# A change to a kernel

A Trainium2 kernel in raw Bass. Each change is traced through the code before it is run; then its result is given, and at the end why.

## The inputs

From the reference program:

~~~python
kernel_name = 'mk_metaformer_d1_conv_nchw256_r2_3d605d'
~~~

The reference program's inputs, by name, type and shape:

~~~text
x: float32 [16, 128, 32, 32]
L0_conv_m1_Win: float32 [2048, 1024]
L0_conv_m1_convw: float32 [1024, 1, 4]
L0_conv_m1_convb: float32 [1024]
L0_conv_m1_Wx: float32 [68, 1024]
L0_conv_m1_Wdt: float32 [1024, 64]
L0_conv_m1_bdt: float32 [1024]
L0_conv_m1_Alog: float32 [1024, 2]
L0_conv_m1_D: float32 [1024]
L0_conv_m1_Wout: float32 [1024, 1024]
L0_conv_m2_Win: float32 [2048, 1024]
L0_conv_m2_convw: float32 [1024, 1, 4]
L0_conv_m2_convb: float32 [1024]
L0_conv_m2_Wx: float32 [68, 1024]
L0_conv_m2_Wdt: float32 [1024, 64]
L0_conv_m2_bdt: float32 [1024]
L0_conv_m2_Alog: float32 [1024, 2]
L0_conv_m2_D: float32 [1024]
L0_conv_m2_Wout: float32 [1024, 1024]
L0_conv_ln1_g: float32 [1024]
L0_conv_ln1_b: float32 [1024]
L0_conv_ln2_g: float32 [1024]
L0_conv_ln2_b: float32 [1024]
L0_conv_W_mid: float32 [128, 128]
L0_conv_W_spa: float32 [1024, 1024]
L0_conv_b_spa: float32 [1024]
L0_conv_W_res: float32 [128, 128]
L0_ffn_W_gat: float32 [128, 16]
L0_ffn_att_src: float32 [4, 4]
L0_ffn_att_dst: float32 [4, 4]
L0_ffn_b_gat: float32 [16]
L0_ffn_ln_gamma: float32 [16]
L0_ffn_ln_beta: float32 [16]
L0_ffn_W1: float32 [4, 128, 256]
L0_ffn_b1: float32 [4, 256]
L0_ffn_W2: float32 [4, 256, 128]
L0_ffn_b2: float32 [4, 128]
L0_ffn_edge_index: int32 [2, 524288]
~~~

## The kernel

This version passes the check below. Parts that the changes do not touch are left out, as marked.

~~~python
from contextlib import ExitStack
import concourse.bass as bass
from concourse import mybir
ALU = mybir.AluOpType
ACT = mybir.ActivationFunctionType
AX = mybir.AxisListType
F32 = mybir.dt.float32
BF16 = mybir.dt.bfloat16
I32 = mybir.dt.int32
P = 128
LOG_P = 7
B, C, S = 16, 128, 1024
# ... lines 13 to 16 left out
QW = 512
# ... lines 18 to 22 left out
BINS = M // P
HEADS, EXP = 4, 4
# ... lines 25 to 38 left out
FR = 64
LOG_FR = 6
LOG_2FR = 7
FD = 48
LOG_GROUP = 5
THIRD = 21846
WIDE = 2 * FR
# ... lines 46 to 48 left out
SUMS = HEADS * (EXP + 1)
OUTS = SUMS + HEADS
class Chain:
    def __init__(self, eng, sem, base=0):
        self.eng, self.sem, self.base, self.n = eng, sem, base, 0
# ... lines 54 to 66 left out
    def end(self, per):
        assert self.n == per, (self.n, per)
def sort_plan():
    plan = []
    for k in range(1, LOG_E + 1):
        if k >= LOG_F:
            plan.append((FLIP, LOG_F - 1, k - LOG_F))
        if k > LOG_F:
            plan.append((TURN, LOG_F - 1, 0))
            plan += [(UP, LOG_F - 1, b) for b in range(k - LOG_F - 1, -1, -1)]
            plan += [(UP, LOG_F - 1 if b < LOG_F - 1 else b - 1, b) for b in range(LOG_F - 1, LOG_P - 1, -1)]
            plan.append((TURN, LOG_F - 1, 0))
        for b in range((LOG_P if k > LOG_F else k) - 1, -1, -1):
            plan.append((BOTH, k, b) if k < LOG_F else (UP, LOG_F - 1 if b < LOG_F - 1 else b - 1, b))
    return plan
def sides(keys, s, b, half):
    r = 1 << b
    if s > b:
        at = keys.rearrange("p (n s m b r) -> p n s m b r", s=2, m=1 << (s - b - 1), b=2, r=r)
        return [at[:, :, half, :, x, :] for x in range(2)]
    at = keys.rearrange("p (b s r) -> p b s r", b=2, s=2)
    return [at[:, x, half, :] for x in range(2)]
# ... lines 89 to 92 left out
UNITS = 6
HEAD = 8
# ... lines 95 to 98 left out
STEPS = TOK_AT + B + 2
PRE_TICKS = (2,) * 4 + (4, 5) * 6
EARLY_TICKS = (4,) * 15
TICKS = 3
PACKETS = 7
# ... lines 104 to 109 stand in the diff
NO_NODE = 1 << 30
PADS = -(-FIRST_LAST // P)
NQ_ALL = B * S // QW
SLOTS = 7
AHEAD = 8
# ... lines 115 to 120 left out
def sort_places(plan):
    stages, groups = {}, {}
    tick, turn, last = 0, 0, None
    places = [(b - B, q) for b in range(B) for q in range(PRE_TICKS[b])]
    firsts = []
    for t in range(STEPS):
        firsts.append(len(places))
        places += [(t, q) for q in range(EARLY_TICKS[t] if t < len(EARLY_TICKS) else TICKS)]
    for n, (kind, _, _) in enumerate(plan):
        if kind == TURN:
            t, q = last
            first = PACKETS * (t + 1) + TURN_LAG[min(q, TICKS - 1)]
            for g in range(KF // QW):
                groups[divmod(first + g, PACKETS)] = (turn, g)
            turn += 1
            tick = firsts[t + 2] + (1 if q >= TICKS - 1 else 0)
        elif kind == FLIP:
            stages.setdefault(last, []).append(n)
        else:
            last = places[tick]
# ... lines 141 to 143 left out
def unit_chunks(t, y):
    s, d = divmod(t - OUT_AT, KC)
    at = UNITS * d + UNITS // 3 * y
    return [4 * KC * s + u for u in range(at, at + UNITS // 3) if u < 4 * KC and 0 <= s < NI]
def program(nc, a, stop=99):
# ... lines 149 to 151 left out
    def sem(name):
        return ctx.enter_context(nc.semaphore(name))
# ... lines 154 to 156 left out
    with ctx:
        stage = ctx.enter_context(ExitStack())
        def sb(name, shape, dt, where=None):
            return (where or ctx).enter_context(nc.sbuf_tensor(name, shape, dt))
        def ps(name, shape, dt, where=None):
            return (where or ctx).enter_context(nc.psum_tensor(name, shape, dt))
        sorted_d, first_d, len_d, sums_d, r_d, sz_d, xt_d, v_d, tab_d = (
            scr[k] for k in ("sorted", "first", "len", "sums", "r", "sz", "xt", "v", "tab"))
        s_passed = sem("s_passed")
        def wait_apart(eng, *waits):
            for sem_, n in waits:
                eng.wait_ge(sem_, n)
            eng.sem_inc(s_passed, 1)
# ... lines 170 to 178 stand in the diff
        key_at = sb("key_at", [P, 1], I32)
        b_at = sb("b_at", [P, 1], I32)
        big = sb("big", [P, 3 * KC * QW], F32)
        tok_t = sb("tokens", [P, B, S], F32)
        tokens = tok_t[:].rearrange("p b n -> p (b n)")
# ... lines 184 to 187 left out
        edge_k = big[:, 6 * FR:7 * FR].bitcast(I32)
        back = big[:, 7 * FR:8 * FR]
        one_f = big[:, 8 * FR:8 * FR + WIDE]
        at = 8 * FR + WIDE
        n_start, lo_cap, bin_f, n_edge, next_lo = (big[:, at + n:at + n + 1] for n in range(5))
# ... lines 193 to 199 stand in the diff
            drop = work[:, 5 * WIDE + 1:6 * WIDE + 2]
            n_drop = merge_k[0]
            edge_f = work[:, 6 * WIDE + 2:6 * WIDE + 2 + FR]
            node_i = work[:, 3 * WIDE:3 * WIDE + FR].bitcast(I32)
            loop_k = work[:, 3 * WIDE + FR:4 * WIDE].bitcast(I32)
            node_x = work[:, 0:FR + 1].bitcast(I32)
            edge_i = work[:, WIDE:WIDE + FR].bitcast(I32)
            v.tensor_copy(lo_at[:, y], next_lo)
            v.memset(half_k[:, WIDE:WIDE + 1], 0)
# ... lines 209 to 213 left out
            for to, op in ((merge_k[0][:, 0:FR], ALU.min), (merge_k[0][:, FR:WIDE], ALU.max)):
                last = v.scalar_tensor_tensor(out=to, in0=edge_k.bitcast(F32), scalar=cap,
# ... lines 216 to 223 left out
            merged = kept[:, 0].bitcast(I32)
            odd, next_one = (merge_k[n][:].bitcast(I32) for n in range(2))
            ck(v.tensor_scalar(half_k[:, 0:WIDE], merged, KEY_LAST, None, ALU.logical_shift_right))
            v.tensor_scalar(odd, half_k[:, 0:WIDE], 1, None, ALU.bitwise_and)
            ck(v.scalar_tensor_tensor(out=next_one, in0=half_k[:, 0:WIDE], scalar=1.0, in1=half_k[:, 1:WIDE + 1],
                                      op0=ALU.add, op1=ALU.is_equal))
            ck(v.tensor_tensor(drop[:, 1:WIDE + 1], next_one, odd, ALU.is_gt))
            yield
            ck(v.tensor_tensor_scan(n_drop[:], one_f, drop[:, 0:WIDE], 0.0, ALU.mult, ALU.add))
# ... lines 233 to 235 left out
            for b in range(LOG_FR):
                d = 1 << b
                ck(v.tensor_scalar(hop_k, kept_i[:, 1], b, 1, ALU.logical_shift_right, ALU.bitwise_and), wait_apart)
                ck(v.copy_predicated(kept[:, :, 0:WIDE - d], hop_k[:, d:WIDE].unsqueeze(1)
                                     .to_broadcast([P, 2, WIDE - d]), kept[:, :, d:WIDE]))
                yield
            merged = kept_i[:, 0, 0:FR]
            v.tensor_scalar(src_at[:, y], merged, M - 1, None, ALU.bitwise_and)
            v.tensor_scalar(node_x[:, 0:1], next_lo, float((KEY_BIAS >> KEY_DST) - 1), None, ALU.add)
            v.tensor_scalar(node_x[:, 1:FR + 1], merged, KEY_DST, None, ALU.logical_shift_right)
            ck(v.tensor_scalar(edge_i, merged, LOG_M, 1, ALU.logical_shift_right, ALU.bitwise_and))
            yield
            if width < FR:
                v.memset(starts[:, y, width:FR], 0.0)
            v.tensor_tensor(starts[:, y, 0:width], node_x[:, 1:width + 1], node_x[:, 0:width], ALU.subtract)
            ck(v.tensor_copy(edge_f[:], edge_i))
            v.tensor_scalar(dummy[:, y], edge_f[:], BIG, -BIG, ALU.mult, ALU.add)
            v.tensor_reduce(n_start, starts[:, y, 0:width], AX.X, ALU.add)
            ck(v.tensor_reduce(n_edge, edge_f[:, 0:width], AX.X, ALU.add))
            v.tensor_copy(n_start_i[:, y], n_start)
            v.tensor_tensor(next_lo, next_lo, n_start, ALU.add)
            ck(v.tensor_tensor(row_pos[:], row_pos[:], n_edge, ALU.add))
            ck(v.tensor_copy(key_at[:], row_pos[:]))
            v.sem_inc(s_idx, 1)
            yield
        s_key = sem("s_key")
        s_idx = sem("s_idx")
        s_const = sem("s_const")
        x_in = a["x"].rearrange("b c h w -> b c (h w)")
        plan = sort_plan()
        stages, groups = sort_places(plan)
        turns = [n for n, step in enumerate(plan) if step[0] == TURN]
        done_at = [0]
        for kind, _, _ in plan:
            done_at.append(done_at[-1] + {UP: 4, BOTH: 4, FLIP: 2, TURN: 0}[kind])
        def keys_in(n):
            return sum(1 for kind, _, _ in plan[:n] if kind != FLIP) % 2
        def half_done(n, half):
            kind, s, _ = plan[n - 1]
            return done_at[n - 1] + (done_at[n] - done_at[n - 1]) // 2 * (half + 1) if s == LOG_F - 1 else done_at[n]
        with ExitStack() as st, nc.Block() as block:
            w = [{k: a[f"m{m}_{k}"] for k in ("WinT", "convw", "convb", "WxT", "WdtT", "bdt", "Alog", "D", "WoutT")}
# ... lines 278 to 409 left out
            def dt_use(j, b=None):
                s, jj = divmod(j, KC)
                per = KC + 1 + 2 * NST
                return per * s + (1 if jj == 0 else 1 + 2 * NST + jj) if b is None else per * s + (2 + b if b >= 0 else 0)
# ... lines 414 to 426 left out
            first_hop = big[:, big_at:big_at + WIDE].bitcast(I32)
# ... lines 428 to 444 left out
            def _(sp):
                def load_in(n):
                    if n < 2 * NJ:
# ... lines 448 to 451 left out
                        at = (j % KC) * P + z * S
                        sp.dma_start(w_in[:, n % WIN], w[layer(j // KC)]["WinT"].rearrange("(k p) n -> p k n", p=P)
                                     [:, :, at:at + P]).then_inc(s_win[n % WIN], 16)
# ... lines 455 to 461 left out
                def load_dt(j):
                    if 0 <= j < NJ:
                        if j >= 2:
                            sp.wait_ge(s_dtm, dt_use(j - 2) + 1)
                        at = (j % KC) * P
                        sp.dma_start(w_dt[:, j % 2], w[layer(j // KC)]["WdtT"][:, at:at + P]).then_inc(s_wdt[j % 2], 16)
                def load_x(m):
                    sp.dma_start(w_x[:], w[m]["WxT"].rearrange("(k p) n -> p k n", p=P)).then_inc(s_wx, 16)
                def load_ln(m):
                    for to, name in ((ln_g, "g"), (ln_b, "b")):
                        sp.dma_start(to, a[f"ln{m + 1}_{name}"].rearrange("(o n) -> o n", o=1).partition_broadcast(P)
# ... lines 473 to 533 left out
                for t in range(STEPS):
# ... lines 535 to 564 left out
                    if n is not None and n < B:
# ... lines 566 to 571 left out
                    elif n is not None and n < B + DIRECT:
# ... lines 573 to 575 left out
                    if n is not None:
# ... lines 577 to 579 left out
                        elif i >= 2:
# ... lines 581 to 587 left out
                    if t == SEARCH - 1:
# ... lines 589 to 591 left out
                        sp.dma_start(sorted_d[0:NE, :].rearrange("(p c) o -> p (c o)", p=P),
                                     last_keys.bitcast(I32)).then_inc(s_stored, 16)
                        sp.wait_ge(s_const, 3)
                        for n in range(PADS):
                            sp.dma_start(sorted_d[NE + n * P:NE + (n + 1) * P, :].rearrange("(o c) x -> o (c x)", o=1),
# ... lines 597 to 625 left out
            def _(g):
# ... lines 627 to 639 left out
                for x in range(3):
                    if x == 2:
                        g.wait_ge(s_rowi, 2)
                    g.indirect_dma_start(row_of[x].bitcast(I32), None,
                                         sorted_d[0:NE, :].rearrange("(r c) o -> r (c o)", c=KF),
                                         bass.IndirectOffsetOnAxis(ap=row_i[:, x:x + 1], axis=0)).then_inc(s_rows, 16)
# ... lines 646 to 661 left out
                for b in range(B):
                    if b == DIRECT:
                        g.wait_ge(s_oc, 4 * KC * (NI - 1))
                        g.wait_ge(s_at, 1)
                        g.indirect_dma_start(edge_k, None, sorted_d[:, :],
                                             bass.IndirectOffsetOnAxis(ap=key_at[:, 0:1], axis=0)).then_inc(s_key, 16)
# ... lines 668 to 688 left out
            def _(t_):
# ... lines 690 to 852 left out
            def _(s_):
# ... lines 854 to 1040 left out
            def _(v):
# ... lines 1042 to 1065 left out
                def sort_stage(n):
                    kind, s, b = plan[n]
                    x = keys_in(n)
                    for half in range(2):
                        if n and plan[n - 1][0] == TURN:
                            v.wait_ge(s_tev, turns.index(n - 1) * GB + GB // 2 * (half + 1))
                        elif n and plan[n - 1][1] == s:
                            v.wait_ge(s_cmp, done_at[n - 1] + (done_at[n] - done_at[n - 1]) // 2 * (half + 1))
                        elif not half:
# ... lines 1075 to 1141 left out
                def norm_second(n):
# ... lines 1143 to 1146 left out
                    v.tensor_scalar(sn, out_ps[:, 2 * (n % 2):2 * (n % 2) + 2].rearrange("p h n -> p (h n)"),
                                    mv[:, n % 2, 0:1], rstd[:, 0:1], ALU.subtract, ALU.mult).then_inc(s_ls, 1)
# ... lines 1149 to 1194 left out
                for n in range(8):
                    op = v.tensor_scalar(bit_i[:, n:n + 1], gray_i[:], n, 1, ALU.logical_shift_right, ALU.bitwise_and)
                ck(op)
                v.tensor_scalar(sign[:], bit_i[:], -2.0, 1.0, ALU.mult, ALU.add)
                ck(v.tensor_scalar(bin_key[:, 0:1], part_i[:], LOG_P + KEY_DST, None, ALU.logical_shift_left))
                v.tensor_scalar(gray_i[:], part_i[:], 1.0, None, ALU.add)
                ck(v.tensor_scalar(bin_key[:, 0:1], bin_key[:, 0:1], KEY_BIAS, None, ALU.bitwise_or))
                for n, x in ((1, part_i), (2, gray_i)):
                    v.tensor_scalar(bin_key[:, n:n + 1], x[:], LOG_P + KEY_LAST, LAST_KEY, ALU.logical_shift_left,
                                    ALU.bitwise_or)
                ck(v.tensor_scalar(bin_key[:, 3:4], gray_i[:], LOG_P + KEY_DST, KEY_BIAS, ALU.logical_shift_left,
# ... lines 1206 to 1209 left out
                first = keys[0][:]
                high = keys[1][:].bitcast(I32)
                v.wait_ge(s_edges, 32)
                ck(v.tensor_scalar(first, src_i, 0.0, float(M), ALU.is_lt, ALU.mult))
                v.tensor_scalar(high, dst_i, LOG_M, None, ALU.logical_shift_right)
                ck(v.tensor_tensor(first, src_i, first, ALU.add))
                v.tensor_scalar(dst_i, dst_i, M - 1, None, ALU.bitwise_and)
                ck(v.tensor_scalar(high, high, 1.0, None, ALU.min))
                ck(v.scalar_tensor_tensor(out=dst_i, in0=high, scalar=float(M), in1=dst_i, op0=ALU.mult, op1=ALU.max))
                v.scalar_tensor_tensor(out=high, in0=first, scalar=float(M - 1), in1=high, op0=ALU.is_ge, op1=ALU.max)
                ck(v.tensor_scalar(src_i, first, float(M - 1), 0.0, ALU.min, ALU.max))
                ck(v.tensor_scalar(first.bitcast(I32), dst_i, KEY_DST, KEY_BIAS | KEY_EDGE, ALU.logical_shift_left,
                                   ALU.bitwise_or))
                ck(v.tensor_tensor(first.bitcast(I32), first.bitcast(I32), src_i, ALU.bitwise_or))
                ck(v.tensor_scalar(dst_i, dst_i, KEY_LAST, LAST_KEY, ALU.logical_shift_left, ALU.bitwise_or))
                v.copy_predicated(first, high, dst_i.bitcast(F32)).then_inc(s_keys, 1)
# ... lines 1226 to 1234 left out
                first_merge = merge(v, Chain(v, s_early), 0, FR, first_work, first_hop)
                for t in range(STEPS):
                    if t == FIRST_MERGE:
                        v.wait_ge(s_key, 16)
# ... lines 1239 to 1268 left out
                    if t == SEARCH + 2:
                        v.wait_ge(s_rows, 32)
                        rows_before(0)
                        v.sem_inc(s_rowi, 1)
                        rows_before(1)
                    if t == SEARCH + 3:
                        v.wait_ge(s_rows, 48)
                        rows_before(2)
                        ck(v.scalar_tensor_tensor(out=ends_f[:], in0=row_f[:], scalar=float(KF), in1=n_in[:],
                                                  op0=ALU.mult, op1=ALU.add))
# ... lines 1279 to 1284 stand in the diff
                        v.wait_ge(s_lend, 48)
                        ends = len_row.rearrange("x o p -> x (o p)")
                        ck(v.tensor_tensor(len_f, ends[:, 2 * P:3 * P], ends[:, P:2 * P], ALU.subtract))
                        ck(v.tensor_reduce(b_over[:], len_f, AX.X, ALU.max))
                        ck(v.tensor_scalar(b_over[:], b_over[:], float(FR - 1 - FIRST_LAST), float(FR), ALU.add, ALU.max))
                        ck(v.tensor_copy(lists_i[:], b_over[:]))
                        ck(v.tensor_scalar(lists_i[:], lists_i[:], LOG_FR, None, ALU.logical_shift_right))
                        v.sem_inc(s_rnd, 1)
# ... lines 1293 to 1305 left out
        s_gc = sem("s_gc")
        s_last = sem("s_last")
        s_more = sem("s_more")
        s_list = sem("s_list")
        s_got = [sem("s_got0"), sem("s_got1")]
        s_mch = sem("s_mch")
# ... lines 1312 to 1317 stand in the diff
        s_packed = sem("s_packed")
        s_block = sem("s_block")
        s_app = sem("s_app")
        s_free = sem("s_free")
        s_turned = sem("s_turned")
# ... lines 1323 to 1337 left out
        at = 3 * EXP * QW
        found = tokens[:, at:at + BINS * OUTS].rearrange("p (n x) -> p n x", x=OUTS)
        at += BINS * OUTS
        rows_n = tokens[:, at:at + BINS * ROW].rearrange("p (n x) -> p n x", x=ROW)
        spare_ring = tokens[:, at:at + EXP * QW]
        at += BINS * ROW
        more_at = at
        more = tokens[:, at:at + BINS * SUMS].rearrange("p (n h e) -> p n h e", h=HEADS, e=EXP + 1)
        at += BINS * SUMS
        two = tokens[:, at:at + 2 * BINS * HEADS].rearrange("p (x n h) -> p x n h", x=2, h=HEADS)
        at += 2 * BINS * HEADS
        base = tokens[:, at:at + BINS * HEADS].rearrange("p (n h) -> p n h", h=HEADS)
        with ExitStack() as st, nc.Block() as block:
            F1 = FR + 1
            work = sb("work", [P, BINS // 8 * FR], F32, st)
            same = work[:].rearrange("p (n f) -> p n f", f=FR)
# ... lines 1354 to 1360 left out
            sum_cap = sb("sum_cap", [P, 1], F32, st)
            out_at = sb("out_at", [P, 2, 1], I32, st)
            b_first = sb("b_first", [P, FIRST_LAST + 1], I32, st)
# ... lines 1364 to 1373 left out
            hold0 = sb("hold0", [P, HEADS, F1], F32, st)
            hold1 = sb("hold1", [P, HEADS, F1], F32, st)
            a_dst = sb("a_dst", [P, HEADS, F1], F32, st)
            sink = sb("sink", [P, HEADS, F1], F32, st)
            logit = sb("logit", [P, HEADS, F1], F32, st)
            peak = sb("peak", [P, HEADS, F1], F32, st)
# ... lines 1380 to 1382 left out
            keep_ps = ps("keep_ps", [P, 3 * QW], F32, st)
            keep = keep_ps[:, 0:SUMS * F1].rearrange("p (h e f) -> p h e f", h=HEADS, e=EXP + 1)
            add = sb("add", [P, HEADS, EXP + 1, F1], F32, st)
            run = sb("run", [P, OUTS, F1], F32, st)
            dist_f = sb("dist_f", [P, FR], F32, st)
            dist = sb("dist", [P, FR], I32, st)
            hop_ps = ps("hop_ps", [P, QW], I32, st)
# ... lines 1390 to 1395 stand in the diff
            big_at += 2 * FR * OUTS
            w1 = big[:, big_at:big_at + EXP * D2].rearrange("p (e f) -> p e f", e=EXP)
            big_at += EXP * D2
            w2 = big[:, big_at:big_at + EXP * FH * P].rearrange("p (e f d) -> p e f d", e=EXP, f=FH)
            big_at += EXP * FH * P
# ... lines 1401 to 1410 left out
            hop_k = hop_ps[:, 0:WIDE]
            of_edge = [b_mark.bitcast(F32), keep_ps[:, SUMS * F1:SUMS * F1 + WIDE]]
            of_edge = [x.rearrange("p (h f) -> p h f", f=FR) for x in of_edge]
            list_w = run[:].rearrange("p x f -> p (x f)")[:, 0:FIRST_LAST].bitcast(I32)
            list_f = keep_ps[:, 0:FIRST_LAST + 1]
            list_i = list_f.bitcast(I32)
            def rounds(eng):
                return eng.value_load(rounds_i[0:1, 0:1], min_val=1, max_val=(NE + P + 2 * FD) // (2 * FD))
# ... lines 1419 to 1421 left out
            def _(sp):
# ... lines 1423 to 1449 left out
                for used in first_sems:
                    sp.sem_clear(used)
            @block.tensor
            def _(t):
# ... lines 1454 to 1464 left out
                for n in range(NQ_ALL * EXP):
# ... lines 1466 to 1469 left out
                    t.matmul(y_ps[:, n % 2], ident[0:1, 0:1].to_broadcast([1, P]),
                             b2[:, e, :].unsqueeze(1).to_broadcast([1, QW // P, P]), start=True, stop=False)
# ... lines 1472 to 1479 left out
            def _(g):
                g.iota(sum_cap[:], pattern=[[0, 1]], base=TR - FR, channel_multiplier=TR,
                       allow_small_or_imprecise_dtypes=True).then_inc(s_gc, 1)
                def load_keys():
                    g.indirect_dma_start(edge_k, None, sorted_d[:, :],
                                         bass.IndirectOffsetOnAxis(ap=key_at[:, 0:1], axis=0)).then_inc(s_key, 16)
                def load_first_last():
                    g.indirect_dma_start(b_first[:, 0:FIRST_LAST], None, sorted_d[:, :],
                                         bass.IndirectOffsetOnAxis(ap=b_at[:, 0:1], axis=0)).then_inc(s_last, 16)
# ... lines 1489 to 1494 stand in the diff
                                             bass.IndirectOffsetOnAxis(ap=src_at[:, y, t:t + 1], axis=0))\
                            .then_inc(s_got[y], 16)
                def append(y):
                    g.indirect_dma_start(sums_d[:, :], bass.IndirectOffsetOnAxis(ap=out_at[:, y, 0:1], axis=0),
                                         sums[:, y].rearrange("p f x -> p (f x)"), None).then_inc(s_app, 16)
                def prepare():
                    load_first_last()
                    g.iota(b_node[:], pattern=[[1, BINS]], base=0, channel_multiplier=BINS)
                    g.iota(list_w, pattern=[[1 << LOG_LIST, FIRST_LAST]], base=1 << LOG_LIST, channel_multiplier=0)
                    g.iota(place_f[:], pattern=[[1, BINS]], base=0, channel_multiplier=0,
                           allow_small_or_imprecise_dtypes=True).then_inc(s_gc, 1)
                def more_lists():
                    with g.Fori(0, lists(g)):
# ... lines 1508 to 1530 stand in the diff
                    pair(False)
                g.wait_ge(s_block, 1)
                append(1)
                wait_apart(g, (s_app, 32 * n + 32 * PAIRS + 16))
# ... lines 1535 to 1544 stand in the diff
                    for n in range(0, BINS, part):
                        mark = b_mark[:, n:n + part].bitcast(F32).unsqueeze(2).to_broadcast([P, part, FR])
                        ck(v.tensor_tensor(same[:], key, mark, ALU.is_equal))
                        ck(v.tensor_reduce(n_same[:, n:n + part], same[:], AX.X, ALU.add))
                    ck(v.tensor_tensor(n_last[:], n_last[:], n_same[:], ALU.add))
                def count_first(ck):
                    n_all = FIRST_LAST
                    node, bit, node_f, far_f, here, gone = (work[:, n * BINS:(n + 1) * BINS] for n in range(6))
                    word = [work[:, n * BINS:(n + 1) * BINS].bitcast(I32) for n in (6, 7)]
                    bit, far = bit.bitcast(I32), node.bitcast(I32)
                    gone = gone.bitcast(I32)
                    v.tensor_scalar(list_at[:], bin_f, float(LAST_KEY >> KEY_LAST), None, ALU.add)
                    v.memset(gone, NO_NODE)
                    ck(v.tensor_scalar(b_first[:, 0:n_all], b_first[:, 0:n_all], KEY_LAST, None, ALU.logical_shift_right))
                    v.memset(b_first[:, n_all:n_all + 1], BINS)
                    v.memset(list_f[:, 0:1], 0.0)
                    ck(v.tensor_scalar(b_first[:, 0:n_all], b_first[:, 0:n_all], list_at[:, 0:1], float(BINS), ALU.subtract,
                                       ALU.min))
                    ck(v.tensor_tensor(list_f[:, 1:n_all + 1], b_first[:, 1:n_all + 1], b_first[:, 0:n_all], ALU.is_equal))
                    v.tensor_scalar(b_first[:, 0:n_all], b_first[:, 0:n_all], NODE_AT, None, ALU.logical_shift_left)
                    ck(v.tensor_tensor_scan(list_f[:, 0:n_all], one_f[:, 0:1].to_broadcast([P, n_all]), list_f[:, 0:n_all], 0.0,
# ... lines 1566 to 1569 left out
                    v.tensor_scalar(n_nodes[:], n_nodes[:], -1.0, float(n_all), ALU.mult, ALU.add)
                    ck(v.tensor_tensor(list_w, list_w, b_first[:, 0:n_all], ALU.bitwise_or))
                    for b in range(LOG_LIST):
                        d = 1 << b
                        if d < n_all:
                            ck(v.tensor_scalar(list_i[:, 0:n_all], list_w, b, 1, ALU.logical_shift_right, ALU.bitwise_and))
                            ck(v.copy_predicated(list_w[:, 0:n_all - d], list_i[:, d:n_all], list_w[:, d:n_all]), wait_apart)
                    v.tensor_scalar(here, place_f[:], n_nodes[:, 0:1], None, ALU.is_lt)
                    ck(v.tensor_scalar(far, list_w[:, 0:BINS], NODE_AT, None, ALU.logical_shift_right))
                    ck(v.tensor_tensor(far_f, far, place_f[:], ALU.subtract))
                    ck(v.tensor_tensor(far, far_f, here, ALU.mult))
                    v.tensor_scalar(bit, here, -1.0, 1.0, ALU.mult, ALU.add)
                    ck(v.tensor_scalar(word[0], list_w[:, 0:BINS], NO_NODE - (1 << LOG_LIST), None, ALU.bitwise_and))
                    ck(v.tensor_tensor(word[0], word[0], far, ALU.bitwise_or))
                    ck(v.copy_predicated(word[0], bit, gone), wait_apart)
                    for n, b in enumerate(range(LOG_P - 1, -1, -1)):
# ... lines 1586 to 1588 left out
                        ck(v.tensor_scalar(bit, old, b, 1, ALU.logical_shift_right, ALU.bitwise_and))
                        ck(v.copy_predicated(new, bit, gone), wait_apart)
                        ck(v.copy_predicated(new[:, d:BINS], bit[:, 0:BINS - d], old[:, 0:BINS - d]), wait_apart)
                    last = word[LOG_P % 2]
                    v.tensor_scalar(far, last, NODE_AT, None, ALU.logical_shift_right)
                    ck(v.tensor_scalar(bit, last, LOG_LIST, (1 << LOG_LIST) - 1, ALU.logical_shift_right, ALU.bitwise_and))
                    ck(v.tensor_tensor(here, far, place_f[:], ALU.is_equal))
                    ck(v.tensor_tensor(node_f, here, bit, ALU.mult))
                    ck(v.tensor_tensor_scan(far_f, node_f, node_f, 0.0, ALU.max, ALU.max))
                    v.tensor_copy(n_last[:, 0:1], far_f[:, 0:1])
                    ck(v.tensor_tensor(n_last[:, 1:BINS], far_f[:, 1:BINS], far_f[:, 0:BINS - 1], ALU.subtract))
                def count_more():
                    with v.Fori(0, lists(v)) as i:
                        ck = Chain(v, s_list)
                        ck(v.tensor_scalar(b_pos[:], b_pos[:], float(FR), float(NE), ALU.add, ALU.min))
                        ck(v.tensor_copy(b_at[:], b_pos[:]))
                        v.sem_inc(s_more, 1)
                        v.wait_ge(s_last, 16 * i + 32)
                        count(ck, b_k[:])
                        v.sem_clear(s_list)
                def spread(x, n):
                    return x.unsqueeze(1).to_broadcast([P, n, FR])
                def compute(ck, y, n):
                    row = by_value
                    start = starts[:, y]
                    v.tensor_scalar(hold0[:, :, 1:F1], spread(start, HEADS), -1.0, 1.0, ALU.mult, ALU.add)
                    ck(v.tensor_scalar(follows[:], start, -1.0, 1.0, ALU.mult, ALU.add))
                    v.tensor_scalar(sink[:, :, 1:F1], spread(start, HEADS), -BIG, None, ALU.mult)
                    ck(v.tensor_tensor_scan(dist_f[:], one_f[:, 0:FR], follows[:], 0.0, ALU.mult, ALU.add))
                    ck(v.tensor_tensor(dist[:], dist_f[:], start, ALU.mult))
                    for b in range(LOG_FR):
                        d = 1 << b
                        ck(v.tensor_scalar(hop[:, b], dist[:], b, 1, ALU.logical_shift_right, ALU.bitwise_and), wait_apart)
                        if b + 1 < LOG_FR:
                            ck(v.copy_predicated(dist[:, 0:FR - d], hop[:, b, d:FR], dist[:, d:FR]))
                    old = first_n[:, :, 0:FR]
                    for b in range(LOG_FR - 1, -1, -1):
# ... lines 1626 to 1628 left out
                        ck(v.copy_predicated(new[:, :, d:FR], hop[:, b, d:FR].unsqueeze(1).to_broadcast([P, HEADS, FR - d]),
                                             old[:, :, 0:FR - d]))
                        old = new
                    for b in range(LOG_2FR):
                        last = v.tensor_scalar(hop_n[:, b:b + 1], n_start_i[:, y], b, 1, ALU.logical_shift_right,
                                               ALU.bitwise_and)
                    ck(v.tensor_tensor(hold1[:, :, 1:F1], old, spread(start, HEADS), ALU.mult))
                    ck(v.tensor_tensor(hold1[:, :, 1:F1], hold1[:, :, 1:F1], spread(dummy[:, y], HEADS), ALU.add))
                    ck(v.tensor_tensor_scan(flat(a_dst), flat(hold0), flat(hold1), 0.0, ALU.mult, ALU.add), wait_apart)
                    for b in range(LOG_2FR):
                        d = 1 << b
                        ck(v.copy_predicated(first_n[:, :, 0:WINDOW - d], hop_n[:, b:b + 1].unsqueeze(2)
                                             .to_broadcast([P, HEADS, WINDOW - d]), first_n[:, :, d:WINDOW]), wait_apart)
                    v.wait_ge(s_turned, 1)
                    v.sem_clear(s_turned)
                    ck(v.tensor_tensor(logit[:, :, 1:F1], row[:, H16:H16 + HEADS], a_dst[:, :, 1:F1], ALU.add))
                    ck(v.scalar_tensor_tensor(out=logit[:, :, 1:F1], in0=logit[:, :, 1:F1], scalar=0.2,
                                              in1=logit[:, :, 1:F1], op0=ALU.mult, op1=ALU.max))
                    ck(v.tensor_tensor_scan(flat(peak), flat(sink), flat(logit), 0.0, ALU.add, ALU.max))
                    v.tensor_tensor(under[:], logit[:, :, 1:F1], peak[:, :, 1:F1], ALU.subtract).then_inc(s_under, 1)
                    ck(v.tensor_tensor(fall[:], peak[:, :, 0:FR], peak[:, :, 1:F1], ALU.subtract))
                    v.scalar_tensor_tensor(out=fall[:], in0=fall[:], scalar=0.0, in1=sink[:, :, 1:F1], op0=ALU.min,
                                           op1=ALU.add).then_inc(s_fall, 1)
                    v.wait_ge(s_w, 1)
                    v.sem_clear(s_w)
                    for x, two_heads in enumerate(of_edge):
                        last = v.tensor_tensor(add[:, 2 * x:2 * x + 2, 0:EXP, 1:F1],
                                               row[:, x * H16 // 2:(x + 1) * H16 // 2]
                                               .rearrange("p (h e) f -> p h e f", e=EXP),
                                               two_heads.unsqueeze(2).to_broadcast([P, 2, EXP, FR]), ALU.mult)
                    ck(last)
                    v.sem_inc(s_added, 1)
                    v.wait_ge(s_fell, 1)
                    v.sem_clear(s_fell)
                    v.wait_ge(s_free, 1)
                    v.sem_clear(s_free)
                    v.tensor_copy(run[:, SUMS:OUTS, 0:FR], peak[:, :, 0:FR])
                    ck(v.tensor_tensor_scan(run[:, 0:SUMS].rearrange("p x f -> p (x f)"), keep_r.rearrange("p x f -> p (x f)"),
                                            add_r.rearrange("p x f -> p (x f)"), 0.0, ALU.mult, ALU.add),
                       wait_apart)
                    for b in range(LOG_FR):
                        d = 1 << b
                        ck(v.copy_predicated(run[:, :, 0:FR - d], hop[:, b, d:FR].unsqueeze(1)
                                             .to_broadcast([P, OUTS, FR - d]), run[:, :, d:FR]), wait_apart)
                    ck(v.tensor_scalar(out_at[:, y], lo_at[:, y], bin_f[:, 0:1], sum_cap[:, 0:1], ALU.add, ALU.min))
                    v.sem_inc(s_packed, 1)
                    v.tensor_copy(logit[:, :, 0:1], peak[:, :, n:n + 1])
                    v.tensor_copy(add_r[:, :, 0:1], run[:, 0:SUMS, n:n + 1])
                    ck(v.tensor_copy(hold1[:, :, 0:1], a_dst[:, :, n:n + 1]))
                for x in (hold0, a_dst, peak, logit, add, hold1, n_last):
# ... lines 1679 to 1690 stand in the diff
                ck(v.tensor_scalar(b_pos[:], b_pos[:], float(FIRST_LAST - FR), None, ALU.add))
                v.sem_clear(s_mch)
                def loop_rounds(ck):
                    v.wait_ge(s_remd, 32)
                    ck(v.tensor_reduce(slots_f[:], rem_row[:], AX.X, ALU.max))
                    ck(v.tensor_scalar(slots_f[:], slots_f[:], float(2 * FD), float(2 * FD), ALU.add, ALU.max))
                    ck(v.tensor_copy(slots_i[:], slots_f[:]))
                    ck(v.tensor_scalar(slots_i[:], slots_i[:], LOG_GROUP, None, ALU.logical_shift_right))
                    ck(v.tensor_scalar(slots_i[:], slots_i[:], THIRD, None, ALU.mult))
                    ck(v.tensor_scalar(rounds_i[:], slots_i[:], 16, None, ALU.logical_shift_right))
                    v.sem_inc(s_count, 1)
                def own_and_last(ck):
# ... lines 1703 to 1706 left out
                    v.tensor_scalar(base, n_last[:].unsqueeze(2).to_broadcast(nodes), 0.0, -BIG, ALU.is_equal, ALU.mult)
                    v.tensor_tensor(two[:, 0], to_dst, a_src, ALU.add)
                    ck(v.tensor_tensor(two[:, 1], to_dst, row_last[:, H16:H16 + HEADS].unsqueeze(1).to_broadcast(nodes),
# ... lines 1710 to 1713 left out
                    ck(v.tensor_tensor(two, two, base.unsqueeze(1).to_broadcast([P, 2, BINS, HEADS]), ALU.subtract))
                    v.sem_inc(s_pre, 1)
                    v.wait_ge(s_pre, 2)
                    v.tensor_tensor(more[:, :, :, 0:EXP], rows_n[:, :, 0:H16].rearrange("p n (h e) -> p n h e", e=EXP),
                                    two[:, 0].unsqueeze(3).to_broadcast(four), ALU.mult)
                    ck(v.tensor_tensor(two[:, 1], two[:, 1], n_last[:].unsqueeze(2).to_broadcast(nodes), ALU.mult))
                    v.tensor_tensor(more[:, :, :, EXP:EXP + 1].rearrange("p n h o -> p n (h o)"), two[:, 0], two[:, 1], ALU.add)
                    ck(v.tensor_tensor(of_last_n, of_last[:].unsqueeze(1).to_broadcast(four),
                                       two[:, 1].unsqueeze(3).to_broadcast(four), ALU.mult))
                    ck(v.tensor_tensor(more[:, :, :, 0:EXP], more[:, :, :, 0:EXP], of_last_n, ALU.add))
                def pair(r, first):
                    ck = Chain(v, s_mch)
                    for y in range(2):
                        if first:
                            turn = r + y + 1 == 2 * PAIRS
                            merged(ck, r + y + 1, 1 - y, FD if turn else FR)
                            if r + y + 2 == 2 * PAIRS:
                                ck(v.scalar_tensor_tensor(out=rem[:], in0=next_lo, scalar=-1.0, in1=lo_cap,
                                                          op0=ALU.mult, op1=ALU.add))
                                ck(v.tensor_tensor(rem[:], rem[:], end_at[:], ALU.add))
                                ck(v.tensor_tensor(rem[:], rem[:], row_pos[:], ALU.subtract))
                                v.sem_inc(s_rem, 1)
                            if r + y == 0:
# ... lines 1737 to 1742 stand in the diff
                                count_more()
# ... lines 1744 to 1757 stand in the diff
                def outcome(n):
                    if 0 <= n < NQ_ALL * EXP:
                        g, e = divmod(n, EXP)
                        if g >= SLOTS and not e:
                            s.wait_ge(s_yst[g % SLOTS], 16 * (g // SLOTS))
# ... lines 1763 to 1775 left out
                def pair(i, work=(), got_before=0):
                    for y in range(2):
                        mine = list(work[y]) if work else []
                        wait_apart(s, (s_got[y], 16 * FR * i + 16 * FR if work else 16 * FD * i + got_before))
                        s.activation(by_value, got[:, y, :, 0:H16 + HEADS].rearrange("p f x -> p x f"), ACT.Copy).then_inc(s_turned, 1)
                        for n in mine[0:1]:
                            expert(n)
                        s.wait_ge(s_under, 1)
                        s.sem_clear(s_under)
                        s.activation(of_edge[0], under[:, 0:2], ACT.Exp)
                        s.activation(of_edge[1], under[:, 2:4], ACT.Exp).then_inc(s_w, 1)
                        s.activation(add[:, :, EXP, 1:F1], under[:], ACT.Exp)
                        s.wait_ge(s_fall, 1)
                        s.sem_clear(s_fall)
                        s.wait_ge(s_added, 1)
                        s.sem_clear(s_added)
                        s.activation(keep[:, :, :, 1:F1], fall[:].unsqueeze(2).to_broadcast([P, HEADS, EXP + 1, FR]),
                                     ACT.Exp).then_inc(s_fell, 1)
                        for n in mine[1:3]:
                            expert(n)
                        s.wait_ge(s_packed, 1)
                        s.sem_clear(s_packed)
                        wait_apart(s, (s_app, 16 * (2 * i + y) + 16))
                        s.activation(sums[:, y], run[:, :, 0:FR].rearrange("p x f -> p f x"),
                                     ACT.Copy).then_inc(s_copied, 1)
                        s.wait_ge(s_copied, 1)
                        s.sem_clear(s_copied)
                        s.sem_inc(s_block, 1)
                        s.sem_inc(s_free, 1)
                        for n in mine[3:]:
                            expert(n)
                share = [NQ_ALL * EXP * r // (2 * PAIRS) for r in range(2 * PAIRS + 1)]
                for i in range(PAIRS):
                    pair(i, [range(share[r], share[r + 1]) for r in (2 * i, 2 * i + 1)])
                outcome(NQ_ALL * EXP - 1)
                s.wait_ge(s_count, 1)
                with s.Fori(0, rounds(s)) as i:
                    pair(i + PAIRS, (), 16 * FR * PAIRS + 16 * FD - 16 * FD * PAIRS)
# ... lines 1814 to 1831 left out
        with ExitStack() as st, nc.Block() as block:
# ... lines 1833 to 1846 left out
            total = found[:, :, 0:SUMS].rearrange("p n (h e) -> p n h e", e=EXP + 1)
            top = found[:, :, SUMS:OUTS]
# ... lines 1849 to 1871 left out
            def _(sp):
# ... lines 1873 to 1901 left out
            def _(t):
# ... lines 1903 to 1919 left out
            def _(s):
# ... lines 1921 to 1945 left out
            def _(v):
                ck = Chain(v, s_nch)
                def spread(x, n):
                    return x.unsqueeze(2).to_broadcast([P, BINS, n])
                def param(i):
                    return params[:, i, :].unsqueeze(1).to_broadcast(wide)
# ... lines 1952 to 1954 left out
                v.tensor_tensor(below[:, 0], top, many[:], ALU.subtract)
                v.tensor_tensor(below[:, 1], base, many[:], ALU.subtract).then_inc(s_lead, 1)
                for i in range(EXP):
                    v.memset(rank[:, :, i:i + 1], float(EXP - 1 - i))
# ... lines 1959 to 1964 left out
                v.tensor_tensor(total, total, below[:, 0].unsqueeze(3).to_broadcast(five), ALU.mult)
                ck(v.tensor_tensor(more, more, below[:, 1].unsqueeze(3).to_broadcast(five), ALU.mult))
# ... lines 1967 to 1970 left out
                ck(v.tensor_tensor(agg[:], total[:, :, :, 0:EXP],
                                   rec[:].unsqueeze(3).to_broadcast([P, BINS, HEADS, EXP]), ALU.mult))
# ... lines 1973 to 1975 left out
                v.tensor_tensor(agg_f, agg_f, spread(vec[0][:], H16), ALU.subtract).then_inc(s_cent, 1)
# ... lines 1977 to 1980 left out
                v.sem_inc(s_nv, 1)
# ... lines 1982 to 1987 left out
                ck(v.tensor_tensor(score[:], score[:], shift[:].unsqueeze(1).to_broadcast([P, BINS, EXP]), ALU.add))
                ck(v.tensor_reduce(vec[0][:], score[:], AX.X, ALU.max))
                ck(v.tensor_tensor(e_score[:], score[:], spread(vec[0][:], EXP), ALU.subtract))
                v.sem_inc(s_nv, 1)
                for d in range(1, EXP):
                    ck(v.tensor_tensor(beats[:, :, 0:EXP - d], score[:, :, 0:EXP - d], score[:, :, d:EXP], ALU.is_ge))
                    ck(v.tensor_tensor(rank[:, :, d:EXP], rank[:, :, d:EXP], beats[:, :, 0:EXP - d], ALU.add))
                    ck(v.tensor_tensor(rank[:, :, 0:EXP - d], rank[:, :, 0:EXP - d], beats[:, :, 0:EXP - d], ALU.subtract))
# ... lines 1996 to 2003 left out
                def fourths(q):
                    if q < NQ_ALL:
# ... lines 2006 to 2011 left out
                        v.tensor_tensor(fourth[:, q % 2].rearrange("p (c d) -> p c d", d=P), y[:, 3],
                                        g_tok[:, 3, j:j + CH].unsqueeze(2).to_broadcast([P, CH, P]),
# ... lines 2014 to 2034 left out
SCRATCH = (("sorted", (NE + PADS * P, 1), I32), ("first", (P, 1), F32), ("len", (3, P), F32),
# ... lines 2036 to 2069 left out
~~~

## The check

Each version is built for the chip and then run in the instruction-level simulator with its race detector on. The run must end, and the outputs must be finite and agree with the reference within bounds. A version can fail by a data race, a semaphore race, a deadlock, NaN or inf, wrong values, a read of memory that it has not written, or a refusal by the build. The simulator fills memory that was never written with NaN and refuses most reads of bytes that still belong to an earlier tile.

## Change 1, to the kernel above

~~~diff
--- before.py
+++ after.py
@@ -104,6 +104,8 @@
 TURN_LAG = (0, 2, 4)
 WIN, WOUT = 3, 4
 PAIRS = 8
+LIST = 2 * PAIRS * FR
+LIST_AT = 6 * WIDE + 2 + FR
 FIRST_LAST = 1152
 LOG_LIST = 11
 NODE_AT = 22
@@ -170,9 +172,11 @@
         ident = sb("ident", [P, P], F32)
         eps5 = sb("eps5", [P, 1], F32)
         eps6 = sb("eps6", [P, 1], F32)
-        places = sb("places", [P, 4], F32)
+        places = sb("places", [P, 8], F32)
         row_pos, b_pos, end_at = (places[:, n:n + 1] for n in range(3))
         b_over = places[0:1, 3:4]
+        list_from, list_shift = places[:, 4:5], places[:, 5:6]
+        list_from_i, list_shift_i = (places[:, n:n + 1].bitcast(I32) for n in (6, 7))
         bin_key = sb("bin_key", [P, 4], I32)
         rounds_i = sb("rounds_i", [1, 1], I32)
         lists_i = sb("lists_i", [1, 1], I32)
@@ -193,7 +197,7 @@
         lo_at = big[:, at + 5:at + 7].rearrange("p (y o) -> p y o", o=1)
         n_start_i = big[:, at + 7:at + 9].bitcast(I32).rearrange("p (y o) -> p y o", o=1)
         big_at = at + 16
-        def merge(v, ck, y, width, work, hop_k):
+        def merge(v, ck, y, width, work, hop_k, edge_k=edge_k):
             merge_k = [work[:, n * WIDE:(n + 1) * WIDE] for n in range(2)]
             kept = work[:, 2 * WIDE:4 * WIDE].rearrange("p (x f) -> p x f", x=2)
             half_k = work[:, 4 * WIDE:5 * WIDE + 1].bitcast(I32)
@@ -1279,6 +1283,8 @@
                         v.sem_inc(s_len, 1)
                         v.tensor_copy(row_pos[:], ends_f[:, 0:1])
                         ck(v.tensor_copy(b_pos[:], ends_f[:, 1:2]))
+                        v.tensor_copy(list_from[:], row_pos[:])
+                        v.tensor_copy(list_from_i[:], row_pos[:])
                         v.tensor_copy(key_at[:], row_pos[:]).then_inc(s_at, 1)
                         v.tensor_copy(b_at[:], b_pos[:])
                     if t == SEARCH + 6:
@@ -1312,6 +1318,8 @@
         s_fall = sem("s_fall")
         s_fell = sem("s_fell")
         s_zero = sem("s_zero")
+        s_all = sem("s_all")
+        s_counted = sem("s_counted")
         s_nw = sem("s_nw")
         s_w = sem("s_w")
         s_added = sem("s_added")
@@ -1390,6 +1398,8 @@
             hop = hop_ps[:, 0:LOG_FR * FR].rearrange("p (b f) -> p b f", f=FR)
             b_mark = hop_ps[:, LOG_FR * FR:QW]
             hop_n = keep_ps[:, SUMS * F1 + WIDE:SUMS * F1 + WIDE + LOG_2FR].bitcast(I32)
+            list_k = work[:, LIST_AT:LIST_AT + P].bitcast(I32)
+            list_bit = keep_ps[:, SUMS * F1 + WIDE + LOG_2FR:SUMS * F1 + WIDE + LOG_2FR + LOG_P].bitcast(I32)
             of_last_n = got.rearrange("p y f x -> p (y f x)")[:, 0:BINS * H16]\
                 .rearrange("p (n h e) -> p n h e", h=HEADS, e=EXP)
             sums = big[:, big_at:big_at + 2 * FR * OUTS].rearrange("p (y f x) -> p y f x", f=FR, x=OUTS)
@@ -1489,6 +1499,9 @@
                 def load_last():
                     g.indirect_dma_start(b_k[:], None, sorted_d[:, :],
                                          bass.IndirectOffsetOnAxis(ap=b_at[:, 0:1], axis=0)).then_inc(s_last, 16)
+                def load_list():
+                    g.indirect_dma_start(b_first[:, 0:LIST], None, sorted_d[:, :],
+                                         bass.IndirectOffsetOnAxis(ap=list_from_i, axis=0)).then_inc(s_all, 16)
                 def gather(y, n, first=0):
                     for t in range(first, n):
                         g.indirect_dma_start(got[:, y, t, :], None, tab_d[:, :],
@@ -1508,23 +1521,29 @@
                         g.wait_ge(s_more, 1)
                         g.sem_clear(s_more)
                         load_last()
-                def pair(first, begin=False):
+                def pair(first, begin=False, end=False):
                     for y in range(2):
                         g.wait_ge(s_idx, 1)
                         g.sem_clear(s_idx)
-                        load_keys()
+                        if begin and not y or end and y or not first:
+                            load_keys()
                         if begin and not y:
                             gather(y, HEAD)
                             prepare()
                             gather(y, FR, HEAD)
+                        elif begin:
+                            gather(y, HEAD)
                             more_lists()
+                            g.wait_ge(s_counted, 1)
+                            load_list()
+                            gather(y, FR, HEAD)
                         else:
                             gather(y, FR if first else FD)
                         g.wait_ge(s_block, 1)
                         g.sem_clear(s_block)
                         append(1 - y)
                 for i in range(PAIRS):
-                    pair(True, i == 0)
+                    pair(True, i == 0, i == PAIRS - 1)
                 g.wait_ge(s_count, 1)
                 n = rounds(g)
                 with g.Fori(0, n):
@@ -1535,10 +1554,34 @@
                 g.sem_inc(s_appended, 1)
             @block.vector
             def _(v):
-                def merged(ck, r, y, width):
-                    v.wait_ge(s_key, 16 * r + 16)
-                    for _ in merge(v, ck, y, width, work, hop_k):
-                        pass
+                def picked(ck, r):
+                    v.tensor_scalar(list_shift[:], row_pos[:], list_from[:, 0:1], float(P - 1 - FR * r), ALU.subtract,
+                                    ALU.add)
+                    at = FR * r - (P - 1)
+                    ck(v.tensor_copy(list_k[:, 0:P - 1], b_first[:, at:at + P - 1]))
+                    ck(v.tensor_scalar(list_shift_i[:], list_shift[:], 0.0, None, ALU.max))
+                    for b in range(LOG_P):
+                        last = v.tensor_scalar(list_bit[:, b:b + 1], list_shift_i[:], b, 1, ALU.logical_shift_right,
+                                               ALU.bitwise_and)
+                    ck(last, wait_apart)
+                    here = b_first[:, at:at + P - 1 + FR]
+                    for b in range(LOG_P - 1, -1, -1):
+                        d = 1 << b
+                        n = FR + d - 1
+                        ck(v.copy_predicated(list_k[:, 0:n], list_bit[:, b:b + 1].to_broadcast([P, n]), here[:, d:n + d]),
+                           wait_apart)
+                        here = list_k
+                def merged(ck, r, y, width, loads=None):
+                    if loads is None and 2 <= r < 2 * PAIRS:
+                        if r == 2:
+                            v.wait_ge(s_all, 16)
+                        picked(ck, r)
+                        for _ in merge(v, ck, y, width, work, hop_k, list_k[:, 0:FR]):
+                            pass
+                    else:
+                        v.wait_ge(s_key, loads if loads is not None else 32 if r == 1 else 48)
+                        for _ in merge(v, ck, y, width, work, hop_k):
+                            pass
                 def count(ck, keys):
                     part = BINS // 8
                     key = keys.bitcast(F32).unsqueeze(1).to_broadcast([P, part, FR])
@@ -1679,12 +1722,12 @@
                     v.memset(x[:], 0.0)
                 v.memset(sink[:], -BIG)
                 v.memset(run[:].rearrange("p x f -> p (x f)")[:, FIRST_LAST:OUTS * F1], 0.0).then_inc(s_zero, 1)
+                v.wait_ge(s_gc, 1)
+                v.tensor_copy(out_at[:, 1], sum_cap[:])
                 v.memset(sums[:, 1], 0.0).then_inc(s_block, 1)
                 v.memset(sums[:, 0], 0.0).then_inc(s_free, 1)
                 v.wait_ge(s_zero, 1)
-                v.wait_ge(s_gc, 1)
                 ck = Chain(v, s_mch)
-                v.tensor_copy(out_at[:, 1], sum_cap[:])
                 v.wait_ge(s_mw, 96)
                 v.memset(first_n[:, :, P:WINDOW], 0.0)
                 ck(v.tensor_copy(first_n[:, :, 0:P].rearrange("p h n -> p n h"), dst_n[:]))
@@ -1737,6 +1780,7 @@
                                 v.wait_ge(s_last, 16)
                                 v.wait_ge(s_gc, 2)
                                 count_first(ck)
+                                v.sem_inc(s_counted, 1)
                                 v.memset(keep_ps[:, 0:SUMS * F1], 0.0)
                                 ck(v.tensor_scalar(b_mark, b_node[:], KEY_LAST, LAST_KEY, ALU.logical_shift_left,
                                                    ALU.bitwise_or))
@@ -1744,14 +1788,14 @@
                             if turn:
                                 loop_rounds(ck)
                         else:
-                            merged(ck, r + y + 1, 1 - y, FD)
+                            merged(ck, 0, 1 - y, FD, r + 16 * y + 64)
                         compute(ck, y, FR if first else FD)
                     v.sem_clear(s_mch)
                 for i in range(PAIRS):
                     pair(2 * i, True)
                 v.wait_ge(s_count, 1)
                 with v.Fori(0, rounds(v)) as i:
-                    pair(2 * i + 2 * PAIRS, False)
+                    pair(32 * i, False)
                 own_and_last(Chain(v, s_mch))
             @block.scalar
             def _(s):
~~~

### Trace

1. Hunks in order.
 - Constants: LIST = 1024, LIST_AT = 6*128+2+64 = 834.
 - `places` grows from 4 to 8 columns, for `list_from`, `list_shift` and two int views.
 - `merge` takes `edge_k` as a parameter.
 - Block one stores `row_pos` in `list_from` and `list_from_i`.
 - New semaphores s_all and s_counted.
 - New views: `list_k` in `work`, `list_bit` in `keep_ps`.
 - gpsimd: `load_list` is added, `load_keys` becomes conditional, and `more_lists` moves from y=0 to y=1 of the first pair.
 - vector: `picked`, a new `merged`, the `out_at` copy moved ahead of the s_block increment, `s_counted` incremented after `count_first`, and new loop arguments.

2. Are the views inside their tensors? `work` has BINS//8*FR = 16*64 = 1024 columns, and `list_k` ends at 834+128 = 962. `edge_f`, the last printed scratch of `merge`, spans 6*WIDE+2 = 770 to 834, so it does not touch `list_k`. `list_bit` starts at 20*65+128+7 = 1435 and ends at 1442, below 1536. The bits lie in bank 2, beside `keep` and `of_edge[1]`. Scalar's writes there for the previous round precede s_fell, and `compute` waits on s_fell before the next `picked` runs. No collision follows.

3. Does the window hold the right keys? For r=2, at = 1; for r=15, at = 833 and the end is 833+127+64 = 1024 = LIST. The first hop, d=64, n=127, reads here[64:191], and `here` has 191 columns. The d=32 hop reads 32:127, and the last, d=1, n=64, reads 1:65. Every read lies in columns already set. The shift is 127 minus the non-edge entries consumed. A negative shift is clipped to 0. That needs at least 128 non-edge entries: either all 128 nodes of the row were empty, or the row is exhausted, and then later keys are beyond the row and capped. The cap's full line is left out, but the clip is consistent with it.

4. Is `ck(v.tensor_copy(list_k..., b_first...))` exact on int32 keys above 2^24? The Trainium skill's VectorE page offers the copy of bf16 data reinterpreted as INT32 as moving the same bytes, so a same-dtype copy keeps the key.

5. Who writes `b_first` for `picked`? `load_list` does, after `g.wait_ge(s_counted, 1)`, incremented after `count_first`, whose last operation is chained by `ck`. The reader at r=2 waits `s_all` for 16. `list_from_i` was written in block one. These bytes are ordered.

6. s_key counts. Block one gives 16. Pair 0, y=0 loads: 32, which r=1 waits for. Pair 7, y=1 loads after merge 15: 48, which r=16 waits for. In the loop each y loads: trip 0 gives 64 and 80, trip 1 gives 96 and 112. The waits are 32*i+64 and 32*i+80. They agree.

7. Does moving `more_lists` block anything? gpsimd reaches y=1 after `g.wait_ge(s_block, 1)`, met by the `sums[:, 1]` memset, and after merge 1's s_idx. Vector increments s_idx in merge 1 before it enters `count_more`, so gpsimd can answer s_more. There is no cycle. `append(1)` now comes before `more_lists` and reads `out_at[:, 1]`. The copy now stands in front of the memset that increments s_block, behind `v.wait_ge(s_gc, 1)`, on an in-order engine. That read is covered.

8. What did the removed s_key traffic order besides data? `merge` ends with `v.sem_inc(s_idx, 1)`. gpsimd does `g.wait_ge(s_idx, 1)` and then `g.sem_clear(s_idx)`. The value never counts past 1, so increment r+1 must come after the clear that consumed increment r. Before the change, merge r+1 waited for 16*(r+1)+16 on s_key, and that load was issued after exactly that clear.

9. First trips now. Merge 1 waits s_key 32, issued after clear 0: ordered. Merge 2 waits s_all 16, issued after clear 1: ordered. Merge 3 enters the `2 <= r < 2 * PAIRS` branch with r != 2, so `merged` waits on nothing from gpsimd.

10. Can `compute(1)`, standing between merge 2 and merge 3 on vector, supply the order? It waits s_turned, s_w, s_fell and s_free.
 - s_turned for round 1 follows scalar's wait on s_got[1], so only gathers of round 1, issued before clear 2.
 - s_under, s_w, s_fall and s_fell pass between vector and scalar only.
 - s_free comes from scalar's end of round 0, whose s_app wait was 16, the initial append.
 - Scalar's s_app wait for 32 comes after s_packed in round 1, and vector does not wait for its result before merge 3. Even append(0) itself precedes clear 2.

 On gpsimd, after the round 1 gathers: wait s_block, append(0), wait s_idx, clear 2. Nothing printed puts clear 2 before merge 3's increment.

11. Consequence: with gpsimd late, s_idx goes 1, then 2, and one clear removes both. The next gpsimd wait would then starve. With usual timing the clear comes early, but order still rests on time alone. A wait for 1 can be met while merge 3's increment is still pending, and that increment is concurrent with the clear.

12. A middle trip, r=8: merge 8 has only `compute(6)` before it, which shows the gathers of round 6, while clear 7 follows those gathers and an append. The gap is the same. The last, r=15, is the same; merge 16 is closed again by s_key 48. Among the hand-shakes that remain, s_block is kept ordered by scalar's s_app waits, and s_free by s_packed. Only s_idx has lost its return path.

13. The lines of `merge` left out (209 to 213, 216 to 223, 233 to 235) could in principle hold a wait, but the same function runs in block one, and nothing printed suggests one on gpsimd. Data, bounds and values appear sound. The fault met first is merge 3's increment of s_idx against gpsimd's wait and clear. It exists on every schedule as a missing order, while a hang would need unusual delay. The forecast is a semaphore race reported by the detector.

Verdict before the run: it fails with a semaphore race (chance of passing: 11 in 100).

### Result

The version failed with a semaphore race.

~~~text
SemaphoreRace: DVE (I-19795) increments semaphore 102:s_idx from 0 to 1 but is not ordered after Pool (I-15775), which cleared it: on hardware the increment may land before that and be discarded.
~~~

## Trying a fix

Step 9 found it: message semaphore 102, s_idx, is incremented by DVE (I-19795) without order after the Pool clear (I-15775), likely merge 3 against clear 2. Each picked merge needs a return signal sent after the preceding clear. Only s_idx lost one; merges that load keep s_key.

~~~diff
--- before.py
+++ after.py
@@ -1321,4 +1321,5 @@
         s_all = sem("s_all")
         s_counted = sem("s_counted")
+        s_seen = sem("s_seen")
         s_nw = sem("s_nw")
         s_w = sem("s_w")
@@ -1526,4 +1527,6 @@
                         g.wait_ge(s_idx, 1)
                         g.sem_clear(s_idx)
+                        if first:
+                            g.sem_inc(s_seen, 1)
                         if begin and not y or end and y or not first:
                             load_keys()
@@ -1576,4 +1579,5 @@
                         if r == 2:
                             v.wait_ge(s_all, 16)
+                        v.wait_ge(s_seen, r)
                         picked(ck, r)
                         for _ in merge(v, ck, y, width, work, hop_k, list_k[:, 0:FR]):
~~~

Clears 0 to r-1 raise s_seen to r, so merge r increments s_idx only after clear r-1. Clear r-1 needs appends fed by scalar's round r-3, whose vector work precedes merge r, so no cycle forms. The count is never cleared and its later increments follow the counted ones on Pool. The loop still uses s_key. The remaining risk is a second fault hidden in the window, such as inexact int32 copying. Chance of passing: 80 in 100.

The patched version passed the check.

The pass confirms that `s_seen` supplies the missing order, which cures the fault; the patched version was not run on a chip. "Each picked merge needs a return signal" is too wide: merge 2 already has `s_all`, so its new wait is redundant. Standing before `picked`, the wait also gives up overlap of `picked` and most of `merge` with a late clear; only the increment needs it. The named pair, merge 3 and clear 2, stays unproven.

## Why change 1 failed

The rule comes from the message: an increment that is not ordered after a clear may be discarded. Before the change, each merge waited on `s_key` for a load that gpsimd issued after the previous clear, and that wait protected the increment. The change takes merges 3 to 15 off those loads and puts no other wait in their place. In the patch `s_seen`, raised after each clear of the first `PAIRS` pairs and never cleared itself, carries the order back; the loop keeps `s_key`.

A chip could be harmed. The engines run independently, so a late clear could drop an increment, and gpsimd would then wait for ever on `s_idx`, at the latest in the last list round, where vector waits for `s_key` 48 (not run).

The trace in hindsight. The forecast was right. Steps 8 to 10 decided it: `compute(1)` proves only round 1's gathers, which precede clear 2. Rechecked: window starts at 1 and ends at 1024, `s_key` 48, 64, 80, 96, 112, `list_bit` to 1442. Step 13 leans on unseen lines of `merge`; the message shows that they do not order the reported increment. The patched version keeps the copy, window, `s_key` counts and moved `more_lists` that steps 2 to 7 closed, so its pass supports those in the simulator. Step 11 is wrong that the next gpsimd wait would starve. After clear 2 has removed both increments, vector can still pass `compute(2)`, and merge 4 then raises `s_idx` and meets that wait. gpsimd stays one increment short until round 15: there it waits for `s_idx` before it issues the load that merge 16 awaits, and neither engine can go on. This is read from the code, not run.

To carry over. When a change removes a load and its wait from a loop whose hand-shake uses `wait_ge(…, 1)` and `sem_clear`, check for each trip what still orders the consumer's clear before the producer's next increment; the removed wait may have been the only return path.
